# A change to a kernel

A Trainium2 kernel in Tile. Each change is traced through the code before it is run; then its result is given, and at the end why.

## The kernel

This version passes the check below. Parts that the changes do not touch are left out, as marked.

~~~python
from contextlib import ExitStack
import numpy as np
import concourse.bass as bass
import concourse.tile as tile
from concourse import mybir
from concourse.masks import make_identity
from concourse._compat import with_exitstack
F32 = mybir.dt.float32
F32R = mybir.dt.float32r
U8 = mybir.dt.uint8
AF = mybir.ActivationFunctionType
ALU = mybir.AluOpType
AX = mybir.AxisListType
PSUM = bass.MemoryType.PSUM
P = 128
FMAX = float(np.finfo(np.float32).max)
@with_exitstack
def decoder_layer(
# ... lines 19 to 28 left out
    ow: bass.AP,
# ... lines 30 to 41 left out
):
    nc = tc.nc
    B, S, E = x.shape
    NT = B * S // P
    TB = S // P
    EC = E // P
    H, KVH, HD = 32, 8, 32
    KVD = KVH * HD
    XH, XD = 16, 64
    R = u1.shape[1]
    RC = R // P
    INTER = u2.shape[0]
# ... lines 54 to 59 left out
    const = ctx.enter_context(tc.tile_pool(name="const", bufs=1, side="left"))
    stat = ctx.enter_context(tc.tile_pool(name="stat", bufs=1, side="left"))
    small = ctx.enter_context(tc.tile_pool(name="small", bufs=4, side="left"))
    ident = const.tile([P, P], F32, name="ident")
    make_identity(nc, ident)
    ones = const.tile([P, P], F32, name="ones")
    nc.gpsimd.memset(ones, 1.0)
    dram = ctx.enter_context(tc.tile_pool(name="dram", bufs=1, space=bass.MemoryType.DRAM))
    x1 = dram.tile([NT, P, E], F32, name="x1")
    xt = []
    mhalf = const.tile([P, NT], F32, name="mhalf")
    nc.gpsimd.memset(mhalf, -0.5)
    flip = [0]
    def evac(dst, src):
        flip[0] ^= 1
        if flip[0]:
            nc.vector.tensor_copy(dst, src)
        else:
            nc.scalar.copy(dst, src)
    def moments(mv, j, xs):
        st = small.tile([P, 2, 6], F32, tag="st", name="st")
        for h in range(2):
            nc.vector.bn_stats(st[:, h, :], xs[:, h * 512 : (h + 1) * 512])
        nc.vector.bn_aggr(mv[:, j, :], st.rearrange("p a b -> p (a b)"))
    def inv_std(rs, mv):
        nc.gpsimd.tensor_scalar_add(rs, mv[:, :, 1], 1e-5)
        nc.gpsimd.tensor_tensor(rs, rs, mhalf[:, : rs.shape[1]], ALU.pow)
    def transposed(dst, src, psum):
        for h in range(EC // 4):
            ps = psum.tile([P, 4, P], F32, tag="psa", name="ps_t")
            for k in range(4):
                e = h * 4 + k
                nc.tensor.transpose(ps[:, k, :], src[:, e * P : (e + 1) * P], ident)
            evac(dst[:, h * 4 : (h + 1) * 4, :], ps)
    def normed(xs, mv, rs, j, pool):
        xn = pool.tile([P, E], F32, tag="stage", name="xn", bufs=1)
        nc.vector.tensor_scalar(
            xn, xs, mv[:, j, 0:1], rs[:, j : j + 1], ALU.subtract, ALU.mult
        )
        return xn
    def normed_T(dst, t, mv, rs, j, pool, psum):
        transposed(dst, normed(xt[t], mv, rs, j, pool), psum)
    def split(hi, lo, src):
        nc.scalar.copy(hi, src)
        nc.vector.tensor_sub(lo, src, hi)
    mv2 = [
        stat.tile([P, NT - TB, 2], F32, name="mv2a"),
        stat.tile([P, TB, 2], F32, name="mv2b"),
    ]
    rs2 = [
        stat.tile([P, NT - TB], F32, name="rs2a"),
        stat.tile([P, TB], F32, name="rs2b"),
    ]
    def ln2(t):
# ... lines 114 to 121 stand in the diff
        pp = prep_scope.enter_context(
            tc.tile_pool(name="attn_prep", bufs=3, side="left", reuse_waits="tile")
        )
        qT_w = wt.tile([P, EC, E], F32R, name="qT_w")
        kT_w = wt.tile([P, EC, KVD], F32R, name="kT_w")
        vT_w = wt.tile([P, EC, KVD], F32R, name="vT_w")
        oT_w = wt.tile([P, EC, E], F32R, name="oT_w")
        v_sc = wt.tile([P, KVD], F32, name="v_sc")
        o_sc = wt.tile([P, E], F32, name="o_sc")
        def load_x(b):
            out = []
            for t in range(TB):
                xs = xin.tile([P, E], F32, tag="xin", name="xs")
                nc.sync.dma_start(xs, xf[b * TB + t])
# ... lines 136 to 142 stand in the diff
                qs[gh * 512 : (gh + 1) * 512].rearrange("(j r d) -> r j d", j=4, r=4),
            )
        nc.sync.dma_start(prow[8:10, :], ks.rearrange("(c p) -> c p", p=P))
        nc.sync.dma_start(prow[10:12, :], vs.rearrange("(c p) -> c p", p=P))
        nc.sync.dma_start(prow[12:20, :], os_.rearrange("(c p) -> c p", p=P))
        pcol = wt.tile([P, 20], F32, name="pcol")
        ps = psa.tile([P, 20], F32, tag="psa", name="ps_p")
        nc.tensor.transpose(ps, prow, ident[:20, :20])
        nc.vector.tensor_copy(pcol, ps)
        scol = wt.tile([P, 20], F32, name="scol")
        def prep(dst, t, col, rows, permuted_in):
            w = pp.tile([P, E], F32, tag="w", name="w")
            for r0, n, ap in rows:
                nc.sync.dma_start(w[r0 : r0 + n, :], ap)
            s = small.tile([P, 1], F32, tag="s", name="s")
            nc.vector.tensor_reduce(s, w, AX.X, ALU.add, apply_absolute_value=True)
            nc.vector.tensor_scalar(s, s, 1.0 / E, 1e-8, ALU.mult, ALU.max)
            rs = small.tile([P, 1], F32, tag="rs", name="rs")
            nc.vector.reciprocal(rs, s)
            nc.vector.tensor_mul(scol[:, col : col + 1], s, pcol[:, col : col + 1])
            sg = pp.tile([P, E], F32, tag="sg", name="sg")
            if permuted_in:
                for g in range(2):
                    nc.scalar.activation(
                        sg.rearrange("p (g r j d) -> p g r j d", g=2, r=4, j=4)[:, g],
                        w.rearrange("p (g j r d) -> p g r j d", g=2, j=4, r=4)[:, g],
                        AF.Sign,
                        scale=rs,
                    )
            else:
                nc.scalar.activation(sg, w, AF.Sign, scale=rs)
            for h in range(2):
                ps = psa.tile([P, 4, P], F32, tag="psa", name="ps_w")
                for k in range(4):
                    e = h * 4 + k
                    nc.tensor.transpose(ps[:, k, :], sg[:, e * P : (e + 1) * P], ident)
                evac(dst[:, h * 4 : (h + 1) * 4, t * P : (t + 1) * P], ps)
        def as_row(dst, t, col):
            dg = pp.tile([P, P], F32, tag="dg", name="dg")
            nc.vector.tensor_scalar_mul(dg, ident, scol[:, col : col + 1])
            ps = psa.tile([P, P], F32, tag="psa", name="ps_d")
            nc.tensor.matmul(ps, ones, dg, start=True, stop=True)
            nc.vector.tensor_copy(dst[:, t * P : (t + 1) * P], ps)
        def plain_rows(w, t):
            return [(0, P, w[t * P : (t + 1) * P, :])]
        for t in range(2):
            prep(kT_w, t, 8 + t, plain_rows(kw, t), False)
        for t in range(2):
            prep(vT_w, t, 10 + t, plain_rows(vw, t), False)
            as_row(v_sc, t, 10 + t)
        for c in range(EC):
            gh, r = c // 4, c % 4
            rows = []
            for j in range(4):
# ... lines 197 to 391 stand in the diff
        nc.sync.dma_start(xt[t], x1[t])
    fw = ctx.enter_context(tc.tile_pool(name="ffn_w", bufs=1, side="right", reuse_waits="tile"))
    mv3 = [stat.tile([P, 2 * TB, 2], F32, name=f"mv3_{i}") for i in range(B // 2)]
    rs3 = [stat.tile([P, 2 * TB], F32, name=f"rs3_{i}") for i in range(B // 2)]
    u1_sb = fw.tile([P, EC, R], F32, name="u1_sb")
    v1_sb = fw.tile([P, RC, 2 * INTER], F32, name="v1_sb")
    b1_row = fw.tile([2 * NF, P], F32, name="b1_row")
    b1_col = fw.tile([P, 2 * NF], F32, name="b1_col")
    with ExitStack() as ph:
        xw = ph.enter_context(tc.tile_pool(name="x_w", bufs=1, side="right", reuse_waits="tile"))
        wk_ = ph.enter_context(tc.tile_pool(name="x_work", bufs=2, side="left", reuse_waits="tile"))
        psa = ph.enter_context(tc.tile_pool(name="x_psa", bufs=3, space=PSUM))
        pss = ph.enter_context(tc.tile_pool(name="x_pss", bufs=3, space=PSUM))
        pso = ph.enter_context(tc.tile_pool(name="x_pso", bufs=2, space=PSUM))
        wqd_sb = xw.tile([P, EC, P], F32, name="wqd_sb")
        wqk_sb = xw.tile([P, E], F32, name="wqk_sb")
        wkvd_sb = xw.tile([P, EC, 2, XD], F32, name="wkvd_sb")
        wvu_sb = xw.tile([XD, E], F32, name="wvu_sb")
        for i in range(2):
            nc.sync.dma_start(wkvd_sb[:, :, i, :], wkvd.rearrange("(e p) l -> p e l", p=P))
        nc.sync.dma_start(wvu_sb, wvu)
        nc.sync.dma_start(wqd_sb, wqd.rearrange("(e p) l -> p e l", p=P))
        nc.sync.dma_start(wqk_sb, wqk)
        class XState:
            pass
        def ctx_unit(st, b, t):
            if t == 0:
                st.cT = wk_.tile([P, EC, S], F32, tag="aT", name="cT", bufs=1)
            c = wk_.tile([P, E], F32, tag="ctx", name="c")
            nc.sync.dma_start(c, cf[b * TB + t])
            transposed(st.cT[:, :, t * P : (t + 1) * P], c, psa)
        def ckv_unit(st):
            ps = psa.tile([P, S], F32, tag="psa", name="ps_c")
            for e in range(EC):
                nc.tensor.matmul(
                    ps,
                    wkvd_sb[:, e].rearrange("p a l -> p (a l)"),
                    st.cT[:, e, :],
                    start=(e == 0),
                    stop=(e == EC - 1),
                )
            st.ckv = wk_.tile([P, S], F32, tag="ckv", name="ckv")
            evac(st.ckv, ps)
        def vup_unit(st, t):
            if t == 0:
                st.v = wk_.tile([P, TB, E], F32, tag="v", name="v")
            for h in range(2):
                ps = psa.tile([P, 512], F32, tag="psa", name="ps_v")
                nc.tensor.matmul(
                    ps,
                    st.ckv[0:XD, t * P : (t + 1) * P],
                    wvu_sb[:, h * 512 : (h + 1) * 512],
                    start=True,
                    stop=True,
                )
                evac(st.v[:, t, h * 512 : (h + 1) * 512], ps)
        def ln_unit(st, b, t):
            g = b * TB + t
            i, j = ln2(g)
            if t == 0:
                st.xT = wk_.tile([P, EC, S], F32, tag="aT", name="xT", bufs=1)
            normed_T(st.xT[:, :, t * P : (t + 1) * P], g, mv2[i], rs2[i], j, wk_, psa)
        def cq_unit(st):
            ps = psa.tile([P, S], F32, tag="psa", name="ps_q")
            for e in range(EC):
                nc.tensor.matmul(
                    ps, wqd_sb[:, e, :], st.xT[:, e, :], start=(e == 0), stop=(e == EC - 1)
                )
            st.cq = wk_.tile([P, S], F32, tag="cq", name="cq")
            nc.vector.tensor_scalar_mul(st.cq, ps, 1.0 / 8.0)
        def cqk_unit(st, c0):
            if c0 == 0:
                st.cqk = wk_.tile([P, EC, S], F32, tag="cqk", name="cqk")
            ps = psa.tile([P, 2, S], F32, tag="psa", name="ps_k")
            for i in range(2):
                c = c0 + i
# ... lines 468 to 470 left out
            evac(st.cqk[:, c0 : c0 + 2, :], ps)
        def proj_units(st, b):
            us = [lambda t=t: ctx_unit(st, b, t) for t in range(TB)]
            us.append(lambda: ckv_unit(st))
            us += [lambda t=t: vup_unit(st, t) for t in range(TB)]
            us += [lambda t=t: ln_unit(st, b, t) for t in range(TB)]
            us.append(lambda: cq_unit(st))
            us += [lambda c=c: cqk_unit(st, c) for c in range(0, EC, 2)]
            return us
        def scores(st, h):
            c, p0 = h // 2, 64 * (h % 2)
            if h % 8 == 0:
                st.sm = small.tile([P, TB, 8], F32, tag="xsm", name="xsm")
            s = pss.tile([P, TB, S], F32, tag="pss", name="s")
            for t in range(TB):
                nc.tensor.matmul(
                    s[:, t, :],
                    st.cqk[p0 : p0 + XD, c, t * P : (t + 1) * P],
                    st.ckv[p0 : p0 + XD, :],
                    start=True,
                    stop=True,
                )
            nm = small.tile([P, TB], F32, tag="nm", name="nm")
            nc.vector.tensor_reduce(nm, s, AX.X, ALU.max, negate=True)
            p = wk_.tile([P, TB, S], F32, tag="p", name="p", bufs=3)
            for t in range(TB):
                nc.scalar.activation(
                    p[:, t, :], s[:, t, :], AF.Exp,
                    bias=nm[:, t : t + 1], accum_out=st.sm[:, t, h % 8 : h % 8 + 1],
                )
            return p, st.sm
        def weighted(st, b, h, p, sm, os):
            ps = psa.tile([P, TB, S], F32, tag="psa", name="ps_pt")
            for k in range(TB):
                for t in range(TB):
                    nc.tensor.transpose(
                        ps[:, k, t * P : (t + 1) * P], p[:, t, k * P : (k + 1) * P], ident
                    )
            pT = wk_.tile([P, TB, S], F32, tag="pT", name="pT")
            evac(pT, ps)
            for t in range(TB):
                for k in range(TB):
                    nc.tensor.matmul(
                        os[t][:, h % 8, :],
                        pT[:, k, t * P : (t + 1) * P],
                        st.v[:, k, h * XD : (h + 1) * XD],
                        start=(k == 0),
                        stop=(k == TB - 1),
                    )
            if h % 8 == 7:
                nc.vector.reciprocal(sm, sm)
                for t in range(TB):
                    g = b * TB + t
                    y = wk_.tile([P, 8, XD], F32, tag="y", name="y", bufs=1)
                    nc.vector.tensor_mul(
                        y, os[t], sm[:, t, :].unsqueeze(2).to_broadcast([P, 8, XD])
                    )
                    xs = xt[g][:, (h // 8) * 512 : (h // 8 + 1) * 512]
                    nc.gpsimd.tensor_add(xs, xs, y.rearrange("p a d -> p (a d)"))
        def attention(st, b, units):
            lag = 2
            ps, os = {}, None
            done = 0
            for n in range(XH + lag):
                if n < XH:
                    ps[n] = scores(st, n)
                while done < len(units) and done * XH < (n + 1) * len(units):
                    units[done]()
                    done += 1
                m = n - lag
                if m >= 0:
                    if m % 8 == 0:
                        os = [pso.tile([P, 8, XD], F32, tag="pso", name="o") for _ in range(TB)]
                    weighted(st, b, m, *ps.pop(m), os)
            while done < len(units):
                units[done]()
                done += 1
        sts = [XState() for _ in range(B)]
        for u in proj_units(sts[0], 0):
            u()
        for b in range(B):
            attention(sts[b], b, proj_units(sts[b + 1], b + 1) if b + 1 < B else [])
            for t in range(TB):
                moments(mv3[b // 2], (b % 2) * TB + t, xt[b * TB + t])
            if b % 2:
                inv_std(rs3[b // 2], mv3[b // 2])
            if b == 0:
# ... lines 558 to 571 left out
                ps = psa.tile([P, 2 * NF], F32, tag="psa", name="ps_b")
                nc.tensor.transpose(ps, b1_row, ident[: 2 * NF, : 2 * NF])
                nc.vector.tensor_copy(b1_col, ps)
    with ExitStack() as ph:
        fw2 = ph.enter_context(tc.tile_pool(name="ffn_w2", bufs=1, side="right", reuse_waits="tile"))
        wk_ = ph.enter_context(tc.tile_pool(name="f_work", bufs=2, side="left", reuse_waits="tile"))
        psa = ph.enter_context(tc.tile_pool(name="f_psa", bufs=2, space=PSUM))
# ... lines 579 to 591 left out
        W = BT * P
        def head(i):
# ... lines 594 to 598 left out
            pT = wk_.tile([P, RC, W], F32, tag="pT", name="pT")
            for r in range(RC):
                ps = psa.tile([P, W], F32, tag="psa", name="ps_p")
# ... lines 602 to 643 left out
        def tail(i, zT):
            for j in range(BT):
                g = i * BT + j
                for h in range(E // 512):
                    ps = psa.tile([P, 512], F32, tag="psa", name="ps_o")
# ... lines 649 to 658 left out
                    xs = xt[g][:, h * 512 : (h + 1) * 512]
                    nc.gpsimd.tensor_add(xs, xs, y)
                nc.sync.dma_start(of[g], xt[g])
        lag = 2
        NB = NT // BT
        pT = head(0)
        for i in range(NB):
            zs = [psz.tile([P, W], F32, tag=f"psz{r}", name=f"ps_z{r}") for r in range(RC)]
            acs = {}
            nxt = None
            for f in range(NF + lag):
                if f < NF:
                    acs[f] = hidden(pT, f)
                if f == NF // 2 and i + 1 < NB:
                    nxt = head(i + 1)
# ... lines 674 to 679 left out
            pT = nxt
# ... lines 681 to 688 left out
def kernel(**inputs):
# ... lines 690 to 696 left out
    for name in _INS:
        a = _np.ascontiguousarray(inputs[name])
        arrays[f"in_{name}_dram"] = a
        args.append(nc.dram_tensor(f"in_{name}_dram", a.shape, _mybir.dt.from_np(a.dtype), kind="ExternalInput").ap())
    for i, (shape, dtype) in enumerate(_OUTS):
        dt = _mybir.dt.from_np(_np.dtype(dtype))
        args.append(nc.dram_tensor(f"out_{i}_dram", shape, dt, kind="ExternalOutput").ap())
# ... lines 704 to 708 left out
~~~

## The check

Each version is built for the chip and then run in the instruction-level simulator with its race detector on. The run must end, and the outputs must be finite and agree with the reference within bounds. A version can fail by a data race, a semaphore race, a deadlock, NaN or inf, wrong values, a read of memory that it has not written, or a refusal by the build. The simulator fills memory that was never written with NaN and refuses most reads of bytes that still belong to an earlier tile. Tile gives a tile its slot at its first write; tiles of one tag take their slots in the order in which the code first writes them, while other ready work may be reordered; a deadlock over slots is found when the kernel is built. The race detector takes semaphore waits and drains, with what follows from them, as order. Queue order serves between TensorE's matmuls and transposes, except in the row-tile case below; on another engine it does not order a compute instruction's write after an earlier compute instruction's read, whatever the distance. It also counts as data races, when nothing orders them, two engines on one PSUM bank and 32-partition quadrant, reads included; two matmuls from different row tiles of one tiling mode into one bank and quadrant; and two Pool instructions in which different Q7 cores both read or both write the same 16 partitions, the cores being counted from each operand's start partition. A wait on an engine's compute instruction covers its earlier compute instructions. Most reads of SBUF or PSUM bytes last written under another tensor's name are refused, padding included.

## Change 1, to the kernel above

~~~diff
--- before.py
+++ after.py
@@ -114,8 +114,8 @@
         return (0, t) if t < NT - TB else (1, t - (NT - TB))
     with ExitStack() as ph:
         wt = ph.enter_context(tc.tile_pool(name="attn_w", bufs=1, side="right"))
-        psa = ph.enter_context(tc.tile_pool(name="a_psa", bufs=4, space=PSUM))
-        pss = ph.enter_context(tc.tile_pool(name="a_pss", bufs=3, space=PSUM))
+        psa = ph.enter_context(tc.tile_pool(name="a_psa", bufs=3, space=PSUM))
+        pss = ph.enter_context(tc.tile_pool(name="a_pss", bufs=4, space=PSUM))
         pso = ph.enter_context(tc.tile_pool(name="a_pso", bufs=1, space=PSUM))
         xin = ph.enter_context(tc.tile_pool(name="x_in", bufs=6, side="left", reuse_waits="tile"))
         prep_scope = ExitStack()
@@ -136,7 +136,7 @@
                 out.append(xs)
             return out
         xb = {0: load_x(0)}
-        prow = wt.tile([20, P], F32, name="prow")
+        prow = pp.tile([20, P], F32, name="prow", bufs=1)
         for gh in range(2):
             nc.sync.dma_start(
                 prow[gh * 4 : (gh + 1) * 4, :].rearrange("r (j d) -> r j d", d=HD),
@@ -197,195 +197,345 @@
                 o0 = ((gh * 4 + j) * 4 + r) * HD
                 rows.append((j * HD, HD, qw[o0 : o0 + HD, :]))
             prep(qT_w, c, c, rows, False)
-        for t in range(EC):
-            prep(oT_w, t, 12 + t, plain_rows(ow, t), True)
-            as_row(o_sc, t, 12 + t)
         xb[1] = load_x(1)
         prep_scope.close()
         wk_ = ph.enter_context(
-            tc.tile_pool(name="attn_work", bufs=2, side="left", reuse_waits="tile")
+            tc.tile_pool(name="attn_work", bufs=1, side="left", reuse_waits="tile")
         )
-        def nan_to_num(dst, y, shape):
-            fin = wk_.tile(shape, U8, tag="fin", name="fin", bufs=1)
-            nc.vector.tensor_scalar(dst, y, -1e6, 1e6, ALU.max, ALU.min)
-            nc.vector.scalar_tensor_tensor(dst, y, -np.inf, dst, ALU.is_ge, ALU.mult)
+        later = []
+        def settle():
+            now = list(later)
+            later.clear()
+            for f in now:
+                f()
+        def nan_to_num(dst, y, shape, then):
+            fin = wk_.tile(shape, U8, tag="fin", name="fin", bufs=2)
+            tmp = wk_.tile(shape, F32, tag="z", name="tmp", bufs=2)
+            nc.gpsimd.tensor_scalar(dst, y, 0.0, 1e6, ALU.max, ALU.min)
+            nc.gpsimd.tensor_scalar(tmp, y, 0.0, -1e6, ALU.min, ALU.max)
+            nc.gpsimd.tensor_add(dst, dst, tmp)
             nc.vector.tensor_scalar(fin, y, 0.0, 0.0, ALU.mult, ALU.is_equal)
-            nc.vector.copy_predicated(dst, fin, y)
+            def finish():
+                nc.vector.copy_predicated(dst, fin, y)
+                if then is not None:
+                    then()
+            later.append(finish)
         class State:
             pass
-        def ln_unit(st, b, t):
-            if t == 0:
-                st.xh = wk_.tile([P, EC, S], F32R, tag="xh", name="xh", bufs=1)
-                st.xl = wk_.tile([P, EC, S], F32R, tag="xl", name="xl", bufs=1)
-                st.mv = small.tile([P, TB, 2], F32, tag="mv1", name="mv1")
-                for i in range(TB):
-                    moments(st.mv, i, xb[b][i])
-                st.rs = small.tile([P, TB], F32, tag="rs1", name="rs1")
-                inv_std(st.rs, st.mv)
-            xn = normed(xb[b][t], st.mv, st.rs, t, wk_)
-            for h in range(EC // 4):
-                ps = psa.tile([P, 4, P], F32, tag="psa", name="ps_t")
-                for k in range(4):
-                    e = h * 4 + k
-                    nc.tensor.transpose(ps[:, k, :], xn[:, e * P : (e + 1) * P], ident)
-                e4, t4 = slice(h * 4, (h + 1) * 4), slice(t * P, (t + 1) * P)
-                split(st.xh[:, e4, t4], st.xl[:, e4, t4], ps)
-        def proj_T(st, w, c0, col0, dst):
-            ps = psa.tile([P, 2, S], F32, tag="psa", name="ps_q")
-            y = wk_.tile([P, 2, S], F32, tag="y", name="y")
-            for i in range(2):
+        def ln_parts(st, b):
+            def part(t):
+                if t == 0:
+                    st.xh = wk_.tile([P, EC, S], F32R, tag="xh", name="xh")
+                    st.xl = wk_.tile([P, EC, S], F32R, tag="xl", name="xl")
+                xn = normed(xb[b][t], st.mv, st.rs, t, wk_)
+                for h in range(EC // 4):
+                    ps = psa.tile([P, 4, P], F32, tag="psa", name="ps_t")
+                    for k in range(4):
+                        e = h * 4 + k
+                        nc.tensor.transpose(ps[:, k, :], xn[:, e * P : (e + 1) * P], ident)
+                    e4, t4 = slice(h * 4, (h + 1) * 4), slice(t * P, (t + 1) * P)
+                    split(st.xh[:, e4, t4], st.xl[:, e4, t4], ps)
+            return [(0.9, lambda t=t: part(t)) for t in range(TB)]
+        def ln_moments(st, b):
+            st.mv = small.tile([P, TB, 2], F32, tag="mv1", name="mv1")
+            for i in range(TB):
+                moments(st.mv, i, xb[b][i])
+            st.rs = small.tile([P, TB], F32, tag="rs1", name="rs1")
+            inv_std(st.rs, st.mv)
+        def proj_T(st, w, c0, col0, dst, then=None):
+            box = {}
+            def part(i):
+                if i == 0:
+                    box["ps"] = psa.tile([P, 2, S], F32, tag="psa", name="ps_q")
+                    box["y"] = wk_.tile([P, 2, S], F32, tag="y", name="y", bufs=2)
+                ps, y = box["ps"], box["y"]
                 c = c0 + i
                 for e in range(EC):
-                    for part in (st.xh, st.xl):
+                    for x_ in (st.xh, st.xl):
                         nc.tensor.matmul(
                             ps[:, i, :],
                             w[:, e, c * P : (c + 1) * P],
-                            part[:, e, :],
-                            start=(e == 0 and part is st.xh),
-                            stop=(e == EC - 1 and part is st.xl),
+                            x_[:, e, :],
+                            start=(e == 0 and x_ is st.xh),
+                            stop=(e == EC - 1 and x_ is st.xl),
                         )
-            for i in range(2):
                 nc.scalar.activation(
                     y[:, i, :], ps[:, i, :], AF.Copy, scale=scol[:, col0 + i : col0 + i + 1]
                 )
-            nan_to_num(dst, y, [P, 2, S])
-        def q_unit(st, c0):
-            if c0 == 0:
-                st.qT = wk_.tile([P, EC, S], F32, tag="qT", name="qT")
-            proj_T(st, qT_w, c0, c0, st.qT[:, c0 : c0 + 2, :])
-        def k_unit(st):
-            st.kT = wk_.tile([P, 2, S], F32, tag="kT", name="kT")
-            proj_T(st, kT_w, 0, 8, st.kT)
-            nc.vector.tensor_scalar_mul(st.kT, st.kT, float(1.0 / np.sqrt(np.float32(HD))))
-        def v_unit(st):
-            st.v = wk_.tile([P, TB, KVD], F32, tag="v", name="v")
-            ps = psa.tile([P, TB, KVD], F32, tag="psa", name="ps_v")
-            y = wk_.tile([P, TB, KVD], F32, tag="y", name="y")
-            for t in range(TB):
+                if i == 1:
+                    nan_to_num(dst(), y, [P, 2, S], then)
+            return [(1.9, lambda i=i: part(i)) for i in range(2)]
+        def q_parts(st, c0):
+            def dst():
+                return st.qT[:, c0 : c0 + 2, :]
+            return proj_T(st, qT_w, c0, c0, dst)
+        def k_parts(st):
+            def dst():
+                st.kT = wk_.tile([P, 2, S], F32, tag="kT", name="kT", bufs=2)
+                st.qT = wk_.tile([P, EC, S], F32, tag="qT", name="qT", bufs=2)
+                return st.kT
+            def then():
+                nc.vector.tensor_scalar_mul(st.kT, st.kT, float(1.0 / np.sqrt(np.float32(HD))))
+            return proj_T(st, kT_w, 0, 8, dst, then)
+        def v_parts(st):
+            box = {}
+            def part(t):
+                if t == 0:
+                    box["ps"] = psa.tile([P, TB, KVD], F32, tag="psa", name="ps_v")
+                    box["y"] = wk_.tile([P, TB, KVD], F32, tag="y", name="y", bufs=2)
+                ps, y = box["ps"], box["y"]
                 for e in range(EC):
-                    for part in (st.xh, st.xl):
+                    for x_ in (st.xh, st.xl):
                         nc.tensor.matmul(
                             ps[:, t, :],
-                            part[:, e, t * P : (t + 1) * P],
+                            x_[:, e, t * P : (t + 1) * P],
                             vT_w[:, e, :],
-                            start=(e == 0 and part is st.xh),
-                            stop=(e == EC - 1 and part is st.xl),
+                            start=(e == 0 and x_ is st.xh),
+                            stop=(e == EC - 1 and x_ is st.xl),
                         )
+                nc.vector.tensor_mul(y[:, t, :], ps[:, t, :], v_sc)
+                if t == TB - 1:
+                    st.v = wk_.tile([P, TB, KVD], F32, tag="v", name="v", bufs=2)
+                    nan_to_num(st.v, y, [P, TB, KVD], None)
+            return [(1.9, lambda t=t: part(t)) for t in range(TB)]
+        def osplit_part(st):
+            st.oh = wk_.tile([P, EC, S], F32R, tag="oh", name="oh")
+            st.ol = wk_.tile([P, EC, S], F32R, tag="ol", name="ol")
+            for c in range(0, EC, 2):
+                split(st.oh[:, c : c + 2, :], st.ol[:, c : c + 2, :], st.on[:, c : c + 2, :])
+        def o_parts(st, b, t, h):
+            g = b * TB + t
+            box = {}
+            def part(half):
+                if half == 0:
+                    box["ps"] = psa.tile([P, 512], F32, tag="psa", name="ps_o")
+                ps = box["ps"]
+                for c in range(half * EC // 2, (half + 1) * EC // 2):
+                    for o_ in (st.oh, st.ol):
+                        nc.tensor.matmul(
+                            ps,
+                            o_[:, c, t * P : (t + 1) * P],
+                            oT_w[:, c, h * 512 : (h + 1) * 512],
+                            start=(c == 0 and o_ is st.oh),
+                            stop=(c == EC - 1 and o_ is st.ol),
+                        )
+                if half:
+                    y = wk_.tile([P, 512], F32, tag="y", name="y", bufs=2)
+                    nc.vector.tensor_mul(y, ps, o_sc[:, h * 512 : (h + 1) * 512])
+                    z = wk_.tile([P, 512], F32, tag="z", name="z", bufs=2)
+                    def then():
+                        xs = xb[b][t][:, h * 512 : (h + 1) * 512]
+                        nc.gpsimd.tensor_add(xs, xs, z)
+                        if h == 1:
+                            later.append(leave)
+                    def leave():
+                        i, j = ln2(g)
+                        moments(mv2[i], j, xb[b][t])
+                        nc.sync.dma_start(x1[g], xb[b][t])
+                    nan_to_num(z, y, [P, 512], then)
+            return [(1.9, lambda i=i: part(i)) for i in range(2)]
+        def o_load(t):
+            w = wk_.tile([P, 2, E], F32, tag=("oh", "ol")[t % 2], name="ow")
+            nc.sync.dma_start(w[:, 0, :], ow[t * P : (t + 1) * P, :])
+            return w
+        def o_sign(w, t):
+            col = 12 + t
+            s = small.tile([P, 1], F32, tag="s", name="s")
+            nc.vector.tensor_reduce(s, w[:, 0, :], AX.X, ALU.add, apply_absolute_value=True)
+            nc.vector.tensor_scalar(s, s, 1.0 / E, 1e-8, ALU.mult, ALU.max)
+            rs = small.tile([P, 1], F32, tag="rs", name="rs")
+            nc.vector.reciprocal(rs, s)
+            nc.vector.tensor_mul(scol[:, col : col + 1], s, pcol[:, col : col + 1])
+            for g in range(2):
+                nc.scalar.activation(
+                    w[:, 1, :].rearrange("p (g r j d) -> p g r j d", g=2, r=4, j=4)[:, g],
+                    w[:, 0, :].rearrange("p (g j r d) -> p g r j d", g=2, j=4, r=4)[:, g],
+                    AF.Sign,
+                    scale=rs,
+                )
+        def o_weight_part(w, t):
+            for h in range(2):
+                ps = psa.tile([P, 4, P], F32, tag="psa", name="ps_w")
+                for k in range(4):
+                    e = h * 4 + k
+                    nc.tensor.transpose(ps[:, k, :], w[:, 1, e * P : (e + 1) * P], ident)
+                evac(oT_w[:, h * 4 : (h + 1) * 4, t * P : (t + 1) * P], ps)
+            dg = wk_.tile([P, 512], F32, tag="z", name="dg", bufs=2)
+            nc.vector.tensor_scalar_mul(dg[:, :P], ident, scol[:, 12 + t : 13 + t])
+            ps = psa.tile([P, P], F32, tag="psa", name="ps_d")
+            nc.tensor.matmul(ps, ones, dg[:, :P], start=True, stop=True)
+            nc.vector.tensor_copy(o_sc[:, t * P : (t + 1) * P], ps)
+        def scores(st, c):
+            gh = c // 4
+            s = [pss.tile([P, TB, S], F32, tag="pss", name="s") for _ in range(4)]
             for t in range(TB):
-                nc.vector.tensor_mul(y[:, t, :], ps[:, t, :], v_sc)
-            nan_to_num(st.v, y, [P, TB, KVD])
-        def o_unit(st, b, t, h):
-            g = b * TB + t
-            ps = psa.tile([P, 512], F32, tag="psa", name="ps_o")
-            for c in range(EC):
-                for part in (st.oh, st.ol):
+                for j in range(4):
+                    p0 = 32 * j
                     nc.tensor.matmul(
-                        ps,
-                        part[:, c, t * P : (t + 1) * P],
-                        oT_w[:, c, h * 512 : (h + 1) * 512],
-                        start=(c == 0 and part is st.oh),
-                        stop=(c == EC - 1 and part is st.ol),
-                    )
-            y = wk_.tile([P, 512], F32, tag="y", name="y")
-            nc.vector.tensor_mul(y, ps, o_sc[:, h * 512 : (h + 1) * 512])
-            z = wk_.tile([P, 512], F32, tag="y", name="z")
-            nan_to_num(z, y, [P, 512])
-            xs = xb[b][t][:, h * 512 : (h + 1) * 512]
-            nc.gpsimd.tensor_add(xs, xs, z)
-            if h == 1:
-                i, j = ln2(g)
-                moments(mv2[i], j, xb[b][t])
-                nc.sync.dma_start(x1[g], xb[b][t])
-        def proj_units(st, b):
-            us = [lambda t=t: ln_unit(st, b, t) for t in range(TB)]
-            us.append(lambda: k_unit(st))
-            us.append(lambda: v_unit(st))
-            us += [lambda c=c: q_unit(st, c) for c in range(0, EC, 2)]
-            return us
-        def out_units(st, b):
-            return [lambda t=t, h=h: o_unit(st, b, t, h) for t in range(TB) for h in range(2)]
-        def scores(st, n):
-            c, j = n // 4, n % 4
-            gh, p0 = c // 4, 32 * j
-            s = pss.tile([P, TB, S], F32, tag="pss", name="s")
-            for t in range(TB):
-                nc.tensor.matmul(
-                    s[:, t, :],
-                    st.qT[p0 : p0 + 32, c, t * P : (t + 1) * P],
-                    st.kT[p0 : p0 + 32, gh, :],
-                    start=True,
-                    stop=True,
-                )
-            nm = small.tile([P, TB], F32, tag="nm", name="nm")
-            nc.vector.tensor_reduce(nm, s, AX.X, ALU.max, negate=True)
-            sm = small.tile([P, TB], F32, tag="sm", name="sm")
-            p = wk_.tile([P, TB, S], F32, tag="p", name="p", bufs=3)
-            for t in range(TB):
-                nc.scalar.activation(
-                    p[:, t, :], s[:, t, :], AF.Exp,
-                    bias=nm[:, t : t + 1], accum_out=sm[:, t : t + 1],
-                )
-            nc.vector.reciprocal(sm, sm)
-            for t in range(TB):
-                nc.vector.tensor_scalar_mul(p[:, t, :], p[:, t, :], sm[:, t : t + 1])
-            return p
-        def weighted(st, n, p, o):
-            c, j = n // 4, n % 4
-            g, p0 = 4 * (c // 4) + j, 32 * j
+                        s[j][:, t, :],
+                        st.qT[p0 : p0 + 32, c, t * P : (t + 1) * P],
+                        st.kT[p0 : p0 + 32, gh, :],
+                        start=True,
+                        stop=True,
+                    )
+            return s
+        def turned(p, on_act):
             ps = psa.tile([P, TB, S], F32, tag="psa", name="ps_pt")
             for k in range(TB):
                 for t in range(TB):
                     nc.tensor.transpose(
                         ps[:, k, t * P : (t + 1) * P], p[:, t, k * P : (k + 1) * P], ident
                     )
-            pT = wk_.tile([P, TB, S], F32, tag="pT", name="pT")
-            evac(pT, ps)
+            pT = wk_.tile([P, TB, S], F32, tag="pT", name="pT", bufs=4)
+            if on_act:
+                nc.scalar.copy(pT, ps)
+            else:
+                nc.vector.tensor_copy(pT, ps)
+            return pT
+        def step(st, c, prev, parts):
+            s = scores(st, c)
+            nm = small.tile([P, 4, TB], F32, tag="nm", name="nm")
+            sm = small.tile([P, TB, 4], F32, tag="sm", name="sm")
+            pTs = []
+            for j in range(4):
+                nc.vector.tensor_reduce(nm[:, j, :], s[j], AX.X, ALU.max, negate=True)
+                if prev is not None:
+                    pTs.append(turned(prev.p[j], j < 3))
+            if prev is not None:
+                po = pso.tile([P, 2, S], F32, tag="pso", name="po")
+                nc.tensor.transpose(
+                    po[:8, 1, :P], prev.sm.rearrange("p t j -> p (t j)"), ident
+                )
+                rT = wk_.tile([8, P], F32, tag="rT", name="rT")
+                nc.vector.tensor_copy(rT, po[:8, 1, :P])
+            cur = State()
+            cur.st, cur.c, cur.sm, cur.p = st, c, sm, []
+            todo = list(parts)
+            for j in range(4):
+                p = wk_.tile([P, TB, S], F32, tag="p", name="p", bufs=4)
+                for t in range(TB):
+                    nc.scalar.activation(
+                        p[:, t, :], s[j][:, t, :], AF.Exp,
+                        bias=nm[:, j, t : t + 1], accum_out=sm[:, t, j : j + 1],
+                    )
+                cur.p.append(p)
+                if j and todo:
+                    settle()
+                    todo.pop(0)()
+            while todo:
+                settle()
+                todo.pop(0)()
+            nc.vector.reciprocal(sm, sm)
+            if prev is not None:
+                weighted(prev, pTs, po, rT)
+            return cur
+        def weighted(prev, pTs, po, rT):
+            st, c = prev.st, prev.c
+            for t in range(TB):
+                nc.tensor.matmul(
+                    po[:, 1, t * P : (t + 1) * P], sel[:, t, :], rT, start=True, stop=True
+                )
+            rb = wk_.tile([P, S], F32, tag="rb", name="rb")
+            nc.scalar.copy(rb, po[:, 1, :])
             for k in range(TB):
-                nc.tensor.matmul(
-                    o[p0 : p0 + 32, :],
-                    st.v[:, k, g * HD : (g + 1) * HD],
-                    pT[:, k, :],
-                    start=(k == 0),
-                    stop=(k == TB - 1),
-                )
-            if j == 3:
-                if c == 0:
-                    st.oh = wk_.tile([P, EC, S], F32R, tag="oh", name="oh")
-                    st.ol = wk_.tile([P, EC, S], F32R, tag="ol", name="ol")
-                split(st.oh[:, c, :], st.ol[:, c, :], o)
-        def attention(st, units):
-            lag = 2
-            ps, o = {}, None
-            done = 0
-            for n in range(H + lag):
-                if n < H:
-                    ps[n] = scores(st, n)
-                while done < len(units) and done * H < (n + 1) * len(units):
-                    units[done]()
-                    done += 1
-                m = n - lag
-                if m >= 0:
-                    if m % 4 == 0:
-                        o = pso.tile([P, S], F32, tag="pso", name="o")
-                    weighted(st, m, ps.pop(m), o)
-            while done < len(units):
-                units[done]()
-                done += 1
+                for j in range(4):
+                    g, p0 = 4 * (c // 4) + j, 32 * j
+                    nc.tensor.matmul(
+                        po[p0 : p0 + 32, 0, :],
+                        st.v[:, k, g * HD : (g + 1) * HD],
+                        pTs[j][:, k, :],
+                        start=(k == 0),
+                        stop=(k == TB - 1),
+                    )
+            if c == 0:
+                st.on = wk_.tile([P, EC, S], F32, tag="on", name="on")
+            nc.vector.tensor_mul(st.on[:, c, :], po[:, 0, :], rb)
+        def last_output(prev):
+            pTs = [turned(p, j % 2 == 0) for j, p in enumerate(prev.p)]
+            po = pso.tile([P, 2, S], F32, tag="pso", name="po")
+            nc.tensor.transpose(po[:8, 1, :P], prev.sm.rearrange("p t j -> p (t j)"), ident)
+            rT = wk_.tile([8, P], F32, tag="rT", name="rT")
+            nc.vector.tensor_copy(rT, po[:8, 1, :P])
+            weighted(prev, pTs, po, rT)
+        sel = const.tile([8, TB, P], F32, name="sel")
+        nc.gpsimd.memset(sel, 1.0)
+        for t in range(TB):
+            nc.gpsimd.affine_select(
+                sel[:, t, :], sel[:, t, :], [[1, P]], ALU.is_ge, 0.0,
+                base=4 * t * 32, channel_multiplier=-32,
+            )
+            nc.gpsimd.affine_select(
+                sel[:, t, :], sel[:, t, :], [[-1, P]], ALU.is_ge, 0.0,
+                base=31 - 4 * t * 32, channel_multiplier=32,
+            )
         sts = [State() for _ in range(B)]
-        for u in proj_units(sts[0], 0):
-            u()
-        for b in range(B):
-            units = out_units(sts[b - 1], b - 1) if b else []
-            if b == B - 1:
-                units.append(lambda: inv_std(rs2[0], mv2[0]))
-            if b + 1 < B:
-                units += proj_units(sts[b + 1], b + 1)
-            if 0 < b < B - 1:
-                xb[b + 1] = load_x(b + 1)
-            attention(sts[b], units)
-        for u in out_units(sts[B - 1], B - 1):
-            u()
-        inv_std(rs2[1], mv2[1])
+        st = sts[0]
+        ln_moments(st, 0)
+        first = ln_parts(st, 0) + k_parts(st) + v_parts(st)
+        for c0 in range(0, EC - 2, 2):
+            first += q_parts(st, c0)
+        for _, f in first:
+            f()
+            settle()
+        oload = {0: o_load(0), 1: o_load(1)}
+        o_sign(oload[0], 0)
+        with tc.manual_schedule(
+            engines={
+                mybir.EngineType.PE,
+                mybir.EngineType.DVE,
+                mybir.EngineType.Activation,
+                mybir.EngineType.Pool,
+            }
+        ):
+            prev = None
+            for b in range(B):
+                parts = q_parts(sts[b], EC - 2)
+                if b + 1 < B:
+                    if 0 < b:
+                        xb[b + 1] = load_x(b + 1)
+                    nxt = sts[b + 1]
+                    parts += ln_parts(nxt, b + 1) + k_parts(nxt)
+                if b:
+                    for t in range(TB):
+                        for h in range(2):
+                            parts += o_parts(sts[b - 1], b - 1, t, h)
+                if b + 1 < B:
+                    parts += v_parts(nxt)
+                    for c0 in range(0, EC - 2, 2):
+                        parts += q_parts(nxt, c0)
+                total = sum(u for u, _ in parts)
+                spent, done = 0.0, 0
+                for c in range(EC):
+                    now = []
+                    if b == 0:
+                        now.append(lambda t=c: o_weight_part(oload.pop(t), t))
+                        if c + 1 < EC:
+                            now.append(lambda t=c: o_sign(oload[t + 1], t + 1))
+                    if c == 0 and b + 1 < B:
+                        ln_moments(nxt, b + 1)
+                    if c == 1 and b:
+                        now.append(lambda: osplit_part(sts[b - 1]))
+                    while done < len(parts) and spent + parts[done][0] / 2 <= total * (c + 1) / EC:
+                        spent += parts[done][0]
+                        now.append(parts[done][1])
+                        done += 1
+                    prev = step(sts[b], c, prev, now)
+                    if b == 0 and c + 2 < EC:
+                        oload[c + 2] = o_load(c + 2)
+                assert done == len(parts)
+            last_output(prev)
+            settle()
+            osplit_part(sts[B - 1])
+            for t in range(TB):
+                for h in range(2):
+                    for _, f in o_parts(sts[B - 1], B - 1, t, h):
+                        f()
+                        settle()
+                if t == 0:
+                    inv_std(rs2[0], mv2[0])
+            while later:
+                settle()
+            inv_std(rs2[1], mv2[1])
     xpool = ctx.enter_context(tc.tile_pool(name="xres", bufs=1, side="left", reuse_waits="tile"))
     for t in range(NT):
         xt.append(xpool.tile([P, E], F32, name=f"x{t}", tag=f"x{t}"))
~~~

### Trace

**1. Hunks.**
- PSUM pools: `a_psa` 4→3, `a_pss` 3→4, `a_pso` 1.
- `prow` moves from `wt` to `pp`, tag `prow`, one slot.
- The `oT_w` preparation leaves the prologue. It returns as `o_load`, `o_sign` and `o_weight_part` just before and during b=0, on tags `oh`, `ol` and `z`.
- `attn_work` defaults to bufs=1, with explicit counts per tag.
- `nan_to_num` puts its clamps on Pool; its last part is deferred through `later`.
- Units become halves. `step` handles four heads at once, and normalisation moves to `on` through `sel`, `rT` and `rb`.
- The loop runs inside `tc.manual_schedule`.

**2. PSUM banks.** The tile `[P, 2, S]` with S=256 is 512 fp32, one 2 KiB bank, and TB=2. The pools take 3+4+1=8 banks, so they fit.

**3. SBUF bytes per partition, against about 208 KiB (224−16 KiB).**
- `wt`: 32768·2 + 8192·2 + 1024 + 4096 + 2·96 = 87232.
- `attn_work`: stage 4096, xh/xl 16384, fin 1024, z 4096, y 4096, kT 4096, v 4096, qT 16384, oh/ol 16384, pT 8192, rT 512, rb 1024, p 8192, on 8192 = 96768.
- `xin`: 24576.
- `const`: ident, ones, mhalf and `sel` (1024), about 2080.
- `small` and `stat` padded to 32 bytes: about 1570.

The sum is about 212226, which leaves a few hundred bytes. B is not printed; the small terms take B=4. Moving `prow` removes 512 bytes from the peak. It fits narrowly.

**4. `prow`.** It is written by five DMAs covering rows 0–19 and read by one transpose into `ps_p`. Nothing reads it after `prep_scope.close()`, and `pp` is already open when it is created.

**5. Row tiles in `scores`.** Do four row tiles (p0 = 0, 32, 64, 96) meet in one bank? Each `s[j]` is its own tile and bank, and both t writes into it come from row tile j. A later step's tile in that slot waits for the exps and the reduce, which wait for the earlier matmuls. No conflict.

**6. The bank `po`.**
- The transpose of `prev.sm` `[128, 8]` writes `po[:8, 1, :P]`, and DVE copies it to `rT`.
- Two `sel` matmuls (K=8, both row tile 0) then read `rT`, so they follow that copy. They overwrite `po[:, 1, :]` with start=True.
- ACT copies `po[:, 1, :]` to `rb` while PE's next writes go to `po[:, 0, :]` of the same bank. Tile serialises two engines on one bank of a tensor, so those matmuls wait.
- The value matmuls use K=128 with output quadrant j. For k=0 the start clears bank × quadrant j only, as the Trainium skill's PSUM page states. k=1 then adds, and the other heads are in other quadrants. The cleared bits of half 1 do not matter, because nothing accumulates there.

**7. Is `sel` right?** It stays 1 where 128t + p − 32k ≥ 0 and 31 − 128t − p + 32k ≥ 0, so k = 4t + p//32. `rT` row k is t·4+j, from `"p t j -> p (t j)"`. Thus `rb[32j+d, t·128+n]` is 1/sum for head j, matching `po[32j+d, 0, query]`. All eight entries of `sm` are written by `accum_out` before `reciprocal(sm, sm)`, and `prev.sm` is read one step later. The values agree.

**8. Deferred work and slots.** Can `y`, `z` or `fin` (two slots each) block?
- `settle()` runs before every part, so a part's `finish` is traced before the next part's tiles. An output part holds `z` and `tmp`, exactly two slots; the next `settle` finishes them. `dg` shares tag `z` only at b=0, where no output part exists.
- `psa`: a half-done projection can hold one of three banks across a step, while `turned` cycles four tiles. Slots come from a free pool, so the other two banks serve; `box` tiles are opened one at a time.

No cycle appears: each reused slot's last access is written earlier in the code.

**9. Part schedule.**
- b=0: total 24.6, 3.075 per step. c=0 takes both q halves (0.95 and 2.85); 4.25 is over. Chunks 6 and 7 of `qT` finish in step 1, before c=6.
- b=1, if a next batch follows: total 39.8, 4.975 per step. c=0 takes the q halves and one `ln` part. Output parts begin after c=0, and `osplit_part` is placed first in c=1's list.
- Last b: total about 19, 2.375 per step. c=0 takes one q half; osplit again leads c=1.
- At c=7 the last test is total − 0.95 ≤ total, so `assert done == len(parts)` holds.

**10. Buffers across batches.**
- `on` has one slot. Batch b first writes it in `weighted` at the end of step (b,1); osplit of b−1 reads it earlier in that step. Chunk 7 of b−1 is written in step (b,0). This closes.
- `xh`/`xl`: the remaining `q_parts(sts[b], 6)` precede `ln_parts(nxt)`.
- `qT`, `kT`, `v` have two slots, for the current and next batch.
- `oh`/`ol` at b=0: `o_load(c+2)` follows the step that pops weight c, of the same tag parity. `[P, 2, E]` F32 and `[P, EC, S]` F32R are both 8192 bytes.
- `xin`: `load_x(b+1)` takes b−2's slots. That batch's `leave` ran during b−1, since v and q parts followed its output parts.

**11. Tail.** `settle()` after `last_output` finishes batch B−2's last output and queues `leave`; the first tail part's `settle` runs it. `inv_std(rs2[0], ...)` comes after t=0, so `mv2[0]` is complete. `while later: settle()` completes `mv2[1]`.

**12. Operands and values.** Pool touches only SBUF (`y`, `dst`, `tmp`, `xs`, `sel` among others), all from partition 0, so Q7 cores never cross. `on` takes one PSUM input. In `nan_to_num`, finite y is restored by `copy_predicated`, and infinities give ±1e6. For NaN the result depends on Pool's max; the Trainium skill does not say, and finite inputs do not reach it.

**13. Weighing.** No fault was followed to a failure. The riskiest access is the `po` bank shared by PE, ACT and DVE, closed by Tile's same-bank dependencies and by `nc.vector.tensor_copy(rT, po[:8, 1, :P])` before `sel`. Remaining risk lies in the narrow SBUF margin and the builder's handling of manual order. The forecast is a pass.

Verdict before the run: it passes the check (chance of passing: 77 in 100).

### Result

The version passed the check.

## Why change 1 passed

A near version was refused by the build:

~~~text
ValueError: I-518: Engine Pool is invalid for TensorScalarPtr instruction. Must be DVE. A scalar_tensor_tensor runs only on the Vector engine (DVE), and the compiler refuses the program. Use nc.vector.scalar_tensor_tensor
  line 477, in decoder_layer: f()
  line 265, in <lambda>: return [(1.9, lambda i=i: part(i)) for i in range(2)]
  line 264, in part: nan_to_num(dst(), y, [P, 2, S], then)
  line 215, in nan_to_num: nc.gpsimd.scalar_tensor_tensor(dst, y, -np.inf, dst, ALU.is_ge, ALU.mult)
~~~

From that version to this one:

~~~diff
--- before.py
+++ after.py
@@ -115,6 +115,6 @@
     with ExitStack() as ph:
         wt = ph.enter_context(tc.tile_pool(name="attn_w", bufs=1, side="right"))
-        psa = ph.enter_context(tc.tile_pool(name="a_psa", bufs=4, space=PSUM))
-        pss = ph.enter_context(tc.tile_pool(name="a_pss", bufs=3, space=PSUM))
+        psa = ph.enter_context(tc.tile_pool(name="a_psa", bufs=3, space=PSUM))
+        pss = ph.enter_context(tc.tile_pool(name="a_pss", bufs=4, space=PSUM))
         pso = ph.enter_context(tc.tile_pool(name="a_pso", bufs=1, space=PSUM))
         xin = ph.enter_context(tc.tile_pool(name="x_in", bufs=6, side="left", reuse_waits="tile"))
@@ -137,5 +137,5 @@
             return out
         xb = {0: load_x(0)}
-        prow = wt.tile([20, P], F32, name="prow")
+        prow = pp.tile([20, P], F32, name="prow", bufs=1)
         for gh in range(2):
             nc.sync.dma_start(
@@ -211,7 +211,9 @@
         def nan_to_num(dst, y, shape, then):
             fin = wk_.tile(shape, U8, tag="fin", name="fin", bufs=2)
-            nc.gpsimd.tensor_scalar(fin, y, 0.0, 0.0, ALU.mult, ALU.is_equal)
-            nc.gpsimd.tensor_scalar(dst, y, -1e6, 1e6, ALU.max, ALU.min)
-            nc.gpsimd.scalar_tensor_tensor(dst, y, -np.inf, dst, ALU.is_ge, ALU.mult)
+            tmp = wk_.tile(shape, F32, tag="z", name="tmp", bufs=2)
+            nc.gpsimd.tensor_scalar(dst, y, 0.0, 1e6, ALU.max, ALU.min)
+            nc.gpsimd.tensor_scalar(tmp, y, 0.0, -1e6, ALU.min, ALU.max)
+            nc.gpsimd.tensor_add(dst, dst, tmp)
+            nc.vector.tensor_scalar(fin, y, 0.0, 0.0, ALU.mult, ALU.is_equal)
             def finish():
                 nc.vector.copy_predicated(dst, fin, y)
@@ -459,5 +461,4 @@
         nc.gpsimd.memset(sel, 1.0)
         for t in range(TB):
-            lo = -32 * 4 * t
             nc.gpsimd.affine_select(
                 sel[:, t, :], sel[:, t, :], [[1, P]], ALU.is_ge, 0.0,
~~~

The place that could most easily have broken is the clamp chain that `nan_to_num` moved to Pool: each instruction there must be one that Pool accepts. The near version wrote `nc.gpsimd.scalar_tensor_tensor(dst, y, -np.inf, dst, ALU.is_ge, ALU.mult)`, and the build refused it: "Engine Pool is invalid for TensorScalarPtr instruction. Must be DVE". That rule comes from the message.

This version drops that instruction. Two `nc.gpsimd.tensor_scalar` clamps with immediates, one to 0..1e6 into `dst` and one to -1e6..0 into `tmp`, are joined by `nc.gpsimd.tensor_add(dst, dst, tmp)`. An infinity becomes ±1e6, and `copy_predicated` restores a finite `y`. The kernel before the change used `scalar_tensor_tensor` too, but as `nc.vector.scalar_tensor_tensor`; the engine protected it. The near version's traceback stops at this call in the prologue's `f()`, so that run says nothing of the manual schedule.

The shared `po` bank also holds. `rT` is copied out before the `sel` matmuls, and Tile orders the `rb` copy before the value matmuls in that bank.

On a chip. No chip run of this version is shown, and a pass in the simulator leaves that open.

The trace in hindsight. No single step decided it; the forecast rested on steps 3 to 12 finding no fault. Step 12 came nearest to the near version's fault: it checked Pool's memory and start partitions, but not whether Pool accepts each instruction.

Step 8, "`settle()` runs before every part": false only for the prologue's first part, which no settle precedes and where `later` is still empty; every other part, the tail's first one included, follows a settle.

Step 10, "`load_x(b+1)` takes b−2's slots": false at b=1, where batches 0 and 1 hold four of six `xin` slots and batch 2 takes the two unused ones; it holds at b=2.

The byte sum, 212226 with the B=4 that step 3 takes, and the part totals 24.6, 39.8 and 19 recount. The result settles the doubts on the SBUF margin and on the manual order in this build.

To carry over. When elementwise work moves from `nc.vector` to `nc.gpsimd`, check that Pool accepts each instruction itself as well as its memory: `scalar_tensor_tensor` is refused there, while `tensor_scalar` with immediates and `tensor_add` were accepted in this kernel.
